# A change to a kernel

A Trainium2 kernel in raw Bass. Each change is traced through the code before it is run; then its result is given, and at the end why.

## The inputs

From the reference program:

~~~python
kernel_name = 'mk_perceiver_d1_seqx_r4_75c85e'
~~~

The reference program's inputs, by name, type and shape:

~~~text
x: float32 [2, 64, 256]
ctx_1024: float32 [2, 1024, 256]
L0_xattn_Wq: float32 [256, 256]
L0_xattn_Wk: float32 [256, 256]
L0_xattn_Wv: float32 [256, 256]
L0_xattn_gru_wih: float32 [768, 256]
L0_xattn_gru_whh: float32 [768, 256]
L0_xattn_gru_bih: float32 [768]
L0_xattn_gru_bhh: float32 [768]
L0_xattn_slot_norm_w: float32 [256]
L0_xattn_input_norm_w: float32 [256]
L0_ffn_Wg: float32 [256, 8]
L0_ffn_bg: float32 [8]
L0_ffn_W1: float32 [8, 256, 1024]
L0_ffn_b1: float32 [8, 1024]
L0_ffn_W2: float32 [8, 1024, 256]
L0_ffn_b2: float32 [8, 256]
L0_ffn_gamma: float32 [256]
L0_ffn_beta: float32 [256]
~~~

## The kernel

This version passes the check below.

~~~python
from contextlib import ExitStack
import concourse.bass as bass
from concourse import mybir
F32 = mybir.dt.float32
U32 = mybir.dt.uint32
ALU = mybir.AluOpType
ACT = mybir.ActivationFunctionType
AX_X = mybir.AxisListType.X
P = 128
PI = 3.1415927410125732
class Steps:
    def __init__(self, sem):
        self.sem, self.base, self.local, self.turn, self.per_turn = sem, 0, 0, None, 0
    def after(self, instruction):
        instruction.then_inc(self.sem, 1)
        self.local += 1
        return self.local
    def count(self, local):
        if self.turn is None:
            return self.base + local
        return self.turn * self.per_turn + (self.base + local)
    def enter(self, turn, per_turn):
        self.base, self.local, self.turn, self.per_turn = self.base + self.local, 0, turn, per_turn
    def leave(self, turns):
        assert self.local == self.per_turn, (self.local, self.per_turn)
        self.base, self.local, self.turn = self.base + turns * self.per_turn, 0, None
def perceiver_layer(nc, x, ctx, attn_w, gru_w, expert_w, cols, rows, b2, out):
    B, M, D = ctx.shape
    T = x.shape[0]
    K = T // B
    C = D // P
    E = expert_w.shape[0]
    MT = M // P
    FC = (expert_w.shape[2] // (2 * C)) // P
    FF = FC * P
    G = 3 * C
    TURNS = 3
    HEADS = 16
    DK = D // HEADS
    RMS_EPS, SUM_EPS, LN_EPS, GATE_EPS = 1e-6, 1e-6, 1e-5, 1e-8
    SCALE = float(D) ** -0.5
    assert T == P and B == 2 and C == 2
    W_SLOT, W_IN = 0, C
    B_IH = 2 * C
    B_HH = B_IH + G
    B1 = B_HH + G
    WG = B1 + E * FC
    NCOLS = WG + C * E
    R_IN, R_BG, R_GAMMA, R_BETA = 0, D, D + E, 2 * D + E
    NROWS = 3 * D + E
    assert cols.shape[1] == NCOLS and rows.shape[1] == NROWS
    with ExitStack() as stack:
        def sb(name, shape, dt=F32):
            return stack.enter_context(nc.sbuf_tensor(name, shape, dt))
        def sem(name):
            return stack.enter_context(nc.semaphore(name))
        bank = [None] * 8
        scores_ps = stack.enter_context(nc.psum_tensor("scores_ps", [P, MT, B, T], F32))
        gates_ps = stack.enter_context(nc.psum_tensor("gates_ps", [P, 4 * C, T], F32))
        for i in range(4):
            bank[i] = scores_ps[:, i * MT // 4:(i + 1) * MT // 4, :, :].rearrange("p t b k -> p (t b k)")
        for i in range(2):
            bank[4 + i] = gates_ps[:, i * 2 * C:(i + 1) * 2 * C, :].rearrange("p g k -> p (g k)")
        for i in (6, 7):
            bank[i] = stack.enter_context(nc.psum_tensor(f"bank{i}", [P, 512], F32))[:, :]
        def inside(area):
            at = [0]
            def place(shape):
                n = 1
                for k in shape[1:]:
                    n *= k
                assert at[0] + n <= area.shape[1]
                view = area[:, at[0]:at[0] + n]
                at[0] += n
                if len(shape) == 3:
                    view = view.rearrange("p (a b) -> p a b", a=shape[1])
                return view
            return place
        w1w2 = sb("w1w2", [P, E, 2 * C * FF])
        ctx_n = sb("ctx_n", [P, B, MT, D + 1])
        ctx_t = sb("ctx_t", [P, C, B * M])
        aw = sb("aw", [P, 3, C, D])
        gw = sb("gw", [P, 2, C, G * P])
        w_qk = sb("w_qk", [P, C, D])
        w_vi = sb("w_vi", [P, C, G * P])
        colv = sb("colv", [P, NCOLS])
        rowv = sb("rowv", [P, NROWS])
        b2s = sb("b2s", [E, D])
        xs = sb("xs", [P, D])
        xn = sb("xn", [P, D])
        ident = sb("ident", [P, P])
        ones = sb("ones", [P, P])
        same_batch = sb("same_batch", [P, P])
        same_slot = sb("same_slot", [P, P])
        slots = sb("slots", [P, C, T])
        attn = sb("attn", [P, MT, B, K])
        neg_max = sb("neg_max", [P, MT, B])
        den = sb("den", [P, MT, B])
        loop_tile = inside(aw[:, :, :, :].rearrange("p w c d -> p (w c d)"))
        sq = loop_tile([P, C, T])
        q_t = loop_tile([P, C, T])
        rz = loop_tile([P, 2 * C, T])
        hh = loop_tile([P, C, T])
        half_slots = loop_tile([P, C, T])
        rh = sb("rh", [P, C, T])
        nn = sb("nn", [P, C, T])
        u_n = sb("u_n", [P, D])
        u_t = sb("u_t", [P, C, T])
        rms = sb("rms", [P, T])
        rrms = sb("rrms", [P, T])
        c_inv = sb("c_inv", [P, 1])
        b_rz = sb("b_rz", [P, 2 * C])
        b_hn = sb("b_hn", [P, C])
        ms = sb("ms", [P, B, MT])
        rms_ctx = sb("rms_ctx", [P, B, MT])
        r_ctx = sb("r_ctx", [P, B, MT])
        st6 = sb("st6", [P, 6])
        mv = sb("mv", [P, 2])
        dev = sb("dev", [P, 1])
        eps = sb("eps", [P, 3])
        rstd = sb("rstd", [P, 1])
        later = inside(ctx_t[:, :, :].rearrange("p c m -> p (c m)"))
        x1 = later([P, D])
        red = later([P, DK])
        mean_h = later([P, 1])
        m_t = sb("m_t", [DK, P])
        ang = later([P, P])
        mixw = later([P, P])
        row_sum = sb("row_sum", [P, 1])
        row_inv = sb("row_inv", [P, 1])
        x2 = later([P, D])
        xf_t = later([P, C, T])
        gl = later([P, E])
        g8 = later([P, 8])
        gneg = later([P, 1])
        gsum = later([P, 1])
        ginv = later([P, 1])
        gtop = later([P, 8])
        gix = sb("gix", [P, 8], U32)
        gixf = later([P, 8])
        iota = sb("iota", [P, E])
        pick = later([P, 2, E])
        cw = later([P, E])
        cw_t = sb("cw_t", [E, P])
        h_t = later([P, 4, T])
        acc = later([P, D])
        fin = later([P, D])
        x_in, cols_in, rows_in, b2_in = sem("x_in"), sem("cols_in"), sem("rows_in"), sem("b2_in")
        aw_in, wih_in, whh_in = sem("aw_in"), sem("wih_in"), sem("whh_in")
        ctx_in = [[sem(f"ctx_in{b}_{h}") for h in range(2)] for b in range(B)]
        expert_in = [sem(f"expert_in{e}") for e in range(E)]
        out_done = sem("out_done")
        pool_step, consts_ready = sem("pool_step"), sem("consts_ready")
        vec_step = sem("vec_step")
        ln_ready = sem("ln_ready")
        eps_ready = sem("eps_ready")
        var_ready = sem("var_ready")
        dev_ready = sem("dev_ready")
        x1n_ready = sem("x1n_ready")
        ctx_sq = sem("ctx_sq")
        ctx_sq_vec = sem("ctx_sq_vec")
        ctx_rms = sem("ctx_rms")
        r_ready = sem("r_ready")
        ctx_n_act, ctx_n_vec = sem("ctx_n_act"), sem("ctx_n_vec")
        pair_t = sem("pair_t")
        pair_act, pair_vec = sem("pair_act"), sem("pair_vec")
        x_t = sem("x_t")
        w_qk_done, w_vi_done = sem("w_qk_done"), sem("w_vi_done")
        w_qk_out = sem("w_qk_out")
        w_vi_vec, w_vi_act = sem("w_vi_vec"), sem("w_vi_act")
        slots_ready = sem("slots_ready")
        sq_ready = sem("sq_ready")
        ssq_ready = sem("ssq_ready")
        rms_ready = sem("rms_ready")
        q_raw = sem("q_raw")
        gh_ready = sem("gh_ready")
        q_ready = sem("q_ready")
        scores_ready = sem("scores_ready")
        max_ready = sem("max_ready")
        exp_ready = sem("exp_ready")
        attn_ready = sem("attn_ready")
        u_raw = sem("u_raw")
        u_n_ready = sem("u_n_ready")
        u_turned = sem("u_turned")
        u_ready = sem("u_ready")
        r_done, z_done = sem("r_done"), sem("z_done")
        xn_done = sem("xn_done")
        r_gate = sem("r_gate")
        z_gate = sem("z_gate")
        n_pre = sem("n_pre")
        n_ready = sem("n_ready")
        slots_back = sem("slots_back")
        red_ready, m_raw, m_ready, ang_raw = sem("red_ready"), sem("m_raw"), sem("m_ready"), sem("ang_raw")
        ang_ready, sin_ready, sin2_ready, mix_exp, mix_ready = (
            sem("ang_ready"), sem("sin_ready"), sem("sin2_ready"), sem("mix_exp"), sem("mix_ready"))
        mixed = sem("mixed")
        xf_ready = sem("xf_ready")
        gate_raw, gate_ready, gate_exp, cw_ready, cw_turned, cw_t_ready, bias2 = (
            sem("gate_raw"), sem("gate_ready"), sem("gate_exp"), sem("cw_ready"), sem("cw_turned"),
            sem("cw_t_ready"), sem("bias2"))
        hidden, gelu_done, down_done, y_ready, y_folded = (
            sem("hidden"), sem("gelu_done"), sem("down_done"), sem("y_ready"), sem("y_folded"))
        fin_ready = sem("fin_ready")
        r_ps = bank[6][:, 0:C * T].rearrange("p (c k) -> p c k", c=C)
        q_ps = bank[6][:, C * T:2 * C * T].rearrange("p (c k) -> p c k", c=C)
        z_ps = gates_ps[:, 0:C, :]
        hn_ps = gates_ps[:, 2 * C:3 * C, :]
        xn_ps = [gates_ps[:, 3 * C, :], q_ps[:, 0, :]]
        u_ps = bank[7][:, 0:D + 1]
        ut_ps = [bank[3 - c][:, 0:T] for c in range(C)]
        ssq_ps = bank[7][:, 512 - T:512]
        GROUPS = 4
        GT = MT // GROUPS
        def group(tile, g):
            return tile[:, g * GT:(g + 1) * GT]
        def own_scores(g):
            v = group(scores_ps, g).rearrange("p t b (h k) -> p t (b h) k", h=B)
            return v[:, :, 0:B * B:B + 1, :]
        pair_banks = [4, 5, 7]
        PAIRS = B * MT // 2
        def context_tile(b, t):
            return ctx_n[:, b, t, 0:D].rearrange("p (c m) -> p c m", c=C)
        def squares_at(b, t):
            o = (b * MT + t) * P
            return ctx_t[:, :, o:o + P]
        def pair_act_count(j):
            return j // 2 + 1
        def pair_vec_count(j):
            return (j + 1) // 2
        block = stack.enter_context(nc.Block())
        @block.sync
        def _(sp):
            sp.dma_start(xs[:, :], x[:, :]).then_inc(x_in, 16)
            sp.dma_start(colv[:, :], cols[:, :]).then_inc(cols_in, 16)
            sp.dma_start(aw[:, :, :, :], attn_w[:, :, :, :]).then_inc(aw_in, 16)
            def load_context(b):
                src = ctx[b].rearrange("(p t) d -> p t d", t=MT)
                for h in range(2):
                    part = slice(h * MT // 2, (h + 1) * MT // 2)
                    sp.dma_start(ctx_n[:, b, part, 0:D], src[:, part, :]).then_inc(ctx_in[b][h], 16)
            load_context(0)
            sp.dma_start(gw[:, 0, :, :], gru_w[:, 0, :, :]).then_inc(wih_in, 16)
            load_context(1)
            sp.dma_start(gw[:, 1, :, :], gru_w[:, 1, :, :]).then_inc(whh_in, 16)
            sp.dma_start(rowv[:, :], rows.to_broadcast([P, NROWS])).then_inc(rows_in, 16)
            sp.dma_start(b2s[:, :], b2[:, :]).then_inc(b2_in, 16)
            for e in range(E):
                sp.dma_start(w1w2[:, e, :], expert_w[e]).then_inc(expert_in[e], 16)
            sp.wait_ge(fin_ready, 1)
            sp.dma_start(out[:, :], fin[:, :]).then_inc(out_done, 16)
            sp.wait_ge(out_done, 16)
        @block.gpsimd
        def _(pool):
            def diagonal(m, base):
                return pool.affine_select(out=m[:, :], in_=m[:, :], compare_op=ALU.not_equal, fill=1.0,
                                          base=base, pattern=[[-1, P]], channel_multiplier=1)
            pool.memset(eps[:, 0:1], RMS_EPS).then_inc(eps_ready, 1)
            pool.memset(eps[:, 1:2], LN_EPS).then_inc(eps_ready, 1)
            pool.memset(eps[:, 2:3], SUM_EPS / P).then_inc(eps_ready, 1)
            pool.memset(ident[:, :], 0.0).then_inc(pool_step, 1)
            pool.wait_ge(pool_step, 1)
            diagonal(ident, 0).then_inc(consts_ready, 1)
            pool.memset(ones[:, :], 1.0).then_inc(consts_ready, 1)
            pool.memset(ctx_n[:, :, :, D:D + 1], 1.0).then_inc(consts_ready, 1)
            pool.memset(same_batch[:, :], 0.0).then_inc(pool_step, 1)
            pool.memset(same_slot[:, :], 0.0).then_inc(pool_step, 1)
            pool.wait_ge(pool_step, 3)
            for b in range(B):
                pool.memset(same_batch[b * K:(b + 1) * K, b * K:(b + 1) * K], 1.0).then_inc(consts_ready, 1)
            pool.wait_ge(consts_ready, 3 + B)
            for i, base in enumerate((0, K, -K)):
                diagonal(same_slot, base).then_inc(pool_step, 1)
                pool.wait_ge(pool_step, 4 + i)
            pool.iota(iota[:, :], pattern=[[1, E]], base=0, channel_multiplier=0,
                      allow_small_or_imprecise_dtypes=True).then_inc(consts_ready, 1)
        CONSTS = 3 + B + 1
        @block.scalar
        def _(act):
            def context_squares(b):
                for t in range(1, MT, 2):
                    act.wait_ge(ctx_in[b][t * 2 // MT], 16)
                    last = act.activation(squares_at(b, t), context_tile(b, t), ACT.Square,
                                          accum_out=ms[:, b, t:t + 1])
                last.then_inc(ctx_sq, 1)
            def context_scale(b):
                act.wait_ge(ctx_sq, b + 1)
                act.wait_ge(ctx_sq_vec, b + 1)
                act.activation(rms_ctx[:, b, :], ms[:, b, :], ACT.Sqrt, scale=1.0 / D, bias=eps[:, 0:1])\
                   .then_inc(ctx_rms, 1)
                act.wait_ge(r_ready, b + 1)
                for t in range(1, MT, 2):
                    act.activation(ctx_n[:, b, t, 0:D], ctx_n[:, b, t, 0:D], ACT.Copy,
                                   scale=r_ctx[:, b, t:t + 1]).then_inc(ctx_n_act, 1)
            def copy_pairs(b):
                for j in range(b * MT // 2, (b + 1) * MT // 2, 2):
                    act.wait_ge(pair_t, j + 1)
                    src = bank[pair_banks[j % 3]].rearrange("p (c m) -> p c m", c=C)
                    act.activation(ctx_t[:, :, j * 2 * P:(j + 1) * 2 * P], src, ACT.Copy).then_inc(pair_act, 1)
            def deviation(n):
                act.wait_ge(var_ready, n)
                act.activation(dev[:, :], mv[:, 1:2], ACT.Sqrt, bias=eps[:, 1:2]).then_inc(dev_ready, 1)
            act.wait_ge(eps_ready, 3)
            deviation(1)
            context_squares(0)
            context_scale(0)
            context_squares(1)
            copy_pairs(0)
            context_scale(1)
            copy_pairs(1)
            act.wait_ge(w_vi_done, 1)
            act.wait_ge(cols_in, 16)
            act.activation(w_vi[:, 0, :], scores_ps[:, 0:3, :, :].rearrange("p t b k -> p (t b k)"),
                           ACT.Copy, scale=colv[:, W_IN:W_IN + 1]).then_inc(w_vi_act, 1)
            with act.Fori(0, TURNS) as turn:
                act.wait_ge(ssq_ready, turn + 1)
                act.activation(rms[:, :], ssq_ps, ACT.Sqrt, scale=1.0 / D, bias=eps[:, 0:1]).then_inc(rms_ready, 1)
                for g in range(GROUPS):
                    act.wait_ge(max_ready, turn * GROUPS + (g + 1))
                    for t in range(g * GT, (g + 1) * GT):
                        for b in range(B):
                            last = act.activation(attn[:, t, b, :], scores_ps[:, t, b, b * K:(b + 1) * K], ACT.Exp,
                                                  bias=neg_max[:, t, b:b + 1], accum_out=den[:, t, b:b + 1])
                        last.then_inc(exp_ready, 1)
                act.wait_ge(r_done, turn + 1)
                for c in range(C):
                    last = act.activation(rz[:, c, :], r_ps[:, c, :], ACT.Tanh, scale=0.5, bias=b_rz[:, c:c + 1])
                last.then_inc(r_gate, 1)
                act.wait_ge(z_done, turn + 1)
                for c in range(C):
                    act.activation(rz[:, C + c, :], z_ps[:, c, :], ACT.Tanh, scale=0.5,
                                   bias=b_rz[:, C + c:C + c + 1]).then_inc(z_gate, 1)
                for c in range(C):
                    act.wait_ge(n_pre, turn * C + (c + 1))
                    act.activation(nn[:, c, :], nn[:, c, :], ACT.Tanh,
                                   bias=colv[:, B_IH + 2 * C + c:B_IH + 2 * C + c + 1]).then_inc(n_ready, 1)
            deviation(2)
            act.wait_ge(ang_ready, 1)
            act.activation(ang[:, :], ang[:, :], ACT.Sin, scale=0.5).then_inc(sin_ready, 1)
            act.wait_ge(sin2_ready, 1)
            act.activation(mixw[:, :], mixw[:, :], ACT.Exp).then_inc(mix_exp, 1)
            deviation(3)
            act.wait_ge(gate_ready, 1)
            act.activation(gl[:, :], gl[:, :], ACT.Exp, bias=gneg[:, 0:1], accum_out=gsum[:, 0:1])\
               .then_inc(gate_exp, 1)
            for n in range(E * FC):
                act.wait_ge(hidden, n + 1)
                if n >= 4:
                    act.wait_ge(down_done, n - 3)
                act.activation(h_t[:, n % 4, :], bank[n % 4][:, 0:T], ACT.Gelu,
                               bias=colv[:, B1 + n:B1 + n + 1]).then_inc(gelu_done, 1)
            deviation(4)
        @block.tensor
        def _(pe):
            pe.wait_ge(eps_ready, 3)
            pe.wait_ge(consts_ready, 3)
            pe.wait_ge(ln_ready, 1)
            for c in range(C):
                last = pe.transpose(q_ps[:, c, :], xn[:, c * P:(c + 1) * P], ident[:, :])
            last.then_inc(x_t, 1)
            pe.wait_ge(aw_in, 16)
            for i in range(C):
                for c in range(C):
                    last = pe.matmul(bank[3][:, i * D:(i + 1) * D], aw[:, 0, c, i * P:(i + 1) * P],
                                     aw[:, 1, c, :], start=(c == 0), stop=(c == C - 1))
            last.then_inc(w_qk_done, 1)
            def turn_pair(j):
                b, t = divmod(2 * j, MT)
                pe.wait_ge(ctx_n_vec, b * MT // 2 + t // 2 + 1)
                pe.wait_ge(ctx_n_act, b * MT // 2 + t // 2 + 1)
                if j >= 3:
                    if (j - 3) % 2:
                        pe.wait_ge(pair_vec, pair_vec_count(j - 3))
                    else:
                        pe.wait_ge(pair_act, pair_act_count(j - 3))
                for c in range(C):
                    for k in range(2):
                        o = (2 * c + k) * P
                        last = pe.transpose(bank[pair_banks[j % 3]][:, o:o + P],
                                            ctx_n[:, b, t + k, c * P:(c + 1) * P], ident[:, :])
                last.then_inc(pair_t, 1)
            def combine(i):
                for g0, g1 in ((0, 2 * C), (2 * C, G)) if i == 0 else ((0, C), (C, G)):
                    at = (i * G + g0) * P
                    dst = bank[at // 512][:, at % 512:at % 512 + (g1 - g0) * P]
                    for c in range(C):
                        last = pe.matmul(dst, aw[:, 2, c, i * P:(i + 1) * P], gw[:, 0, c, g0 * P:g1 * P],
                                         start=(c == 0), stop=(c == C - 1))
                last.then_inc(w_vi_done, 1)
            pe.wait_ge(wih_in, 16)
            combine(0)
            for j in range(PAIRS // 2):
                turn_pair(j)
            combine(1)
            for j in range(PAIRS // 2, PAIRS):
                turn_pair(j)
            pe.wait_ge(whh_in, 16)
            with pe.Fori(0, TURNS) as turn:
                def hidden_gate(gate, dst, c):
                    for i in range(C):
                        g = gate * C + i
                        last = pe.matmul(dst[:, i, :], gw[:, 1, c, g * P:(g + 1) * P], slots[:, c, :],
                                         start=(i == 0 and c == 0), stop=False, skip_group_check=True)
                    return last
                for c in range(C):
                    pe.wait_ge(slots_ready, turn * C + (c + 1))
                    hidden_gate(0, r_ps, c)
                pe.wait_ge(w_qk_out, 1)
                for i in range(C):
                    for c in range(C):
                        last = pe.matmul(q_ps[:, i, :], w_qk[:, c, i * P:(i + 1) * P], slots[:, c, :],
                                         start=False, stop=(c == C - 1), skip_group_check=True)
                last.then_inc(q_raw, 1)
                pe.wait_ge(pair_act, PAIRS // 2)
                pe.wait_ge(pair_vec, PAIRS // 2)
                pe.wait_ge(sq_ready, turn + 1)
                for c in range(C):
                    last = pe.matmul(ssq_ps, ones[:, :], sq[:, c, :], start=(c == 0), stop=(c == C - 1))
                last.then_inc(ssq_ready, 1)
                for c in range(C):
                    last = hidden_gate(2, hn_ps, c)
                last.then_inc(gh_ready, 1)
                for c in range(C):
                    hidden_gate(1, z_ps, c)
                pe.wait_ge(w_vi_act, 1)
                pe.wait_ge(w_vi_vec, 1)
                pe.wait_ge(q_ready, turn + 1)
                for g in range(GROUPS):
                    for t in range(g * GT, (g + 1) * GT):
                        for b in range(B):
                            for c in range(C):
                                o = (b * MT + t) * P
                                last = pe.matmul(scores_ps[:, t, b, :], ctx_t[:, c, o:o + P], q_t[:, c, :],
                                                 start=(c == 0), stop=(c == C - 1))
                    last.then_inc(scores_ready, 1)
                for t in range(MT):
                    pe.wait_ge(attn_ready, turn * MT + (t + 1))
                    for b in range(B):
                        last = pe.matmul(u_ps[b * K:(b + 1) * K, :], attn[:, t, b, :], ctx_n[:, b, t, :],
                                         start=(t == 0), stop=(t == MT - 1), skip_group_check=True)
                    if t == 0:
                        pe.matmul(u_ps[:, D:D + 1], ones[:, :], eps[:, 2:3], start=False, stop=False,
                                  skip_group_check=True)
                last.then_inc(u_raw, 1)
                for c in range(C):
                    pe.wait_ge(u_n_ready, turn * C + (c + 1))
                    pe.transpose(ut_ps[c], u_n[:, c * P:(c + 1) * P], ident[:, :]).then_inc(u_turned, 1)
                def input_gate(i, dst, c, **flags):
                    return pe.matmul(dst, w_vi[:, c, i * P:(i + 1) * P], u_t[:, c, :],
                                     stop=(c == C - 1), skip_group_check=True, **flags)
                for c in range(C):
                    pe.wait_ge(u_ready, turn * C + (c + 1))
                    for i in range(C):
                        last = input_gate(i, r_ps[:, i, :], c, start=False)
                last.then_inc(r_done, 1)
                for i in range(C):
                    for c in range(C):
                        last = input_gate(C + i, z_ps[:, i, :], c, start=False)
                last.then_inc(z_done, 1)
                for i in range(C):
                    if i == 1:
                        pe.wait_ge(r_gate, turn + 1)
                    for c in range(C):
                        last = input_gate(2 * C + i, xn_ps[i], c, start=(i == 1 and c == 0))
                    last.then_inc(xn_done, 1)
            pe.wait_ge(slots_ready, (TURNS + 1) * C)
            for c in range(C):
                last = pe.transpose(bank[6][:, c * P:(c + 1) * P], slots[:, c, :], ident[:, :])
            last.then_inc(slots_back, 1)
            pe.wait_ge(consts_ready, CONSTS)
            pe.wait_ge(red_ready, 1)
            pe.matmul(bank[7][0:DK, 0:P], red[:, :], same_slot[:, :], start=True, stop=True).then_inc(m_raw, 1)
            pe.wait_ge(m_ready, 1)
            pe.matmul(bank[7][:, P:2 * P], m_t[:, :], m_t[:, :], start=True, stop=True).then_inc(ang_raw, 1)
            pe.wait_ge(x1n_ready, 1)
            pe.wait_ge(mix_ready, 1)
            pe.matmul(bank[6][:, 0:D], mixw[:, :], xn[:, :], start=True, stop=True).then_inc(mixed, 1)
            pe.wait_ge(ln_ready, 2)
            for c in range(C):
                last = pe.transpose(bank[7][:, c * T:(c + 1) * T], xn[:, c * P:(c + 1) * P], ident[:, :])
            last.then_inc(x_t, 1)
            pe.wait_ge(xf_ready, 1)
            for c in range(C):
                last = pe.matmul(bank[6][:, 0:E], xf_t[:, c, :], colv[:, WG + c * E:WG + (c + 1) * E],
                                 start=(c == 0), stop=(c == C - 1))
            last.then_inc(gate_raw, 1)
            def up(n):
                e, f = divmod(n, FC)
                if f == 0:
                    pe.wait_ge(expert_in[e], 16)
                if n >= 4:
                    pe.wait_ge(gelu_done, n - 3)
                for c in range(C):
                    last = pe.matmul(bank[n % 4][:, 0:T], w1w2[:, e, c * FF + f * P:c * FF + (f + 1) * P],
                                     xf_t[:, c, :], start=(c == 0), stop=(c == C - 1))
                last.then_inc(hidden, 1)
            def down(n):
                e, f = divmod(n, FC)
                pe.wait_ge(gelu_done, n + 1)
                if f == 0 and e >= 2:
                    pe.wait_ge(y_folded, e - 1)
                o = C * FF + f * D
                last = pe.matmul(bank[4 + e % 2][:, 0:D], h_t[:, n % 4, :], w1w2[:, e, o:o + D],
                                 start=(f == 0), stop=(f == FC - 1))
                last.then_inc(down_done, 1)
            LAG = 2
            for n in range(E * FC + LAG):
                if n < E * FC:
                    up(n)
                if n >= LAG:
                    down(n - LAG)
                if n == 6:
                    pe.wait_ge(cw_ready, 1)
                    pe.transpose(bank[7][0:E, 256:256 + P], cw[:, :], ident[:, :]).then_inc(cw_turned, 1)
                if n == 8:
                    pe.wait_ge(cw_t_ready, 1)
                    pe.wait_ge(b2_in, 16)
                    pe.matmul(bank[6][:, 256:256 + D], cw_t[:, :], b2s[:, :], start=True, stop=True)\
                      .then_inc(bias2, 1)
        @block.vector
        def _(dve):
            steps = Steps(vec_step)
            def step(instruction):
                dve.wait_ge(vec_step, steps.count(steps.after(instruction)))
            def layernorm_stats(src):
                step(dve.bn_stats(st6[:, :], src))
                dve.bn_aggr(mv[:, :], st6[:, :]).then_inc(var_ready, 1)
            def layernorm_scale(n):
                dve.wait_ge(dev_ready, n)
                step(dve.reciprocal(rstd[:, :], dev[:, :]))
            def layernorm(dst, src):
                return dve.tensor_scalar(dst, src, mv[:, 0:1], rstd[:, 0:1], ALU.subtract, ALU.mult)
            dve.wait_ge(x_in, 16)
            layernorm_stats(xs[:, :])
            layernorm_scale(1)
            layernorm(xn[:, :], xs[:, :]).then_inc(ln_ready, 1)
            dve.wait_ge(cols_in, 16)
            step(dve.tensor_tensor(b_rz[:, :], colv[:, B_IH:B_IH + 2 * C], colv[:, B_HH:B_HH + 2 * C], ALU.add))
            dve.tensor_scalar(b_rz[:, :], b_rz[:, :], 0.5, None, ALU.mult)
            dve.tensor_scalar(b_hn[:, :], colv[:, B_HH + 2 * C:B_HH + G], 0.5, None, ALU.mult)
            dve.wait_ge(x_t, 1)
            dve.tensor_copy(slots[:, :, :], q_ps).then_inc(slots_ready, C)
            def context_squares(b):
                for t in range(0, MT, 2):
                    dve.wait_ge(ctx_in[b][t * 2 // MT], 16)
                    last = dve.tensor_tensor_reduce(squares_at(b, t), context_tile(b, t), context_tile(b, t), 1.0, 0.0,
                                                    ALU.mult, ALU.add, ms[:, b, t:t + 1])
                last.then_inc(ctx_sq_vec, 1)
            def context_scale(b):
                dve.wait_ge(ctx_rms, b + 1)
                dve.reciprocal(r_ctx[:, b, :], rms_ctx[:, b, :]).then_inc(r_ready, 1)
                dve.wait_ge(r_ready, b + 1)
                for t in range(0, MT, 2):
                    dve.tensor_scalar(ctx_n[:, b, t, 0:D], ctx_n[:, b, t, 0:D], r_ctx[:, b, t:t + 1], None,
                                      ALU.mult).then_inc(ctx_n_vec, 1)
            def copy_pairs(b):
                for j in range(b * MT // 2 + 1, (b + 1) * MT // 2, 2):
                    dve.wait_ge(pair_t, j + 1)
                    src = bank[pair_banks[j % 3]].rearrange("p (c m) -> p c m", c=C)
                    dve.tensor_copy(ctx_t[:, :, j * 2 * P:(j + 1) * 2 * P], src).then_inc(pair_vec, 1)
            context_squares(0)
            context_scale(0)
            context_squares(1)
            copy_pairs(0)
            context_scale(1)
            copy_pairs(1)
            dve.wait_ge(w_qk_done, 1)
            dve.wait_ge(rows_in, 16)
            for i in range(C):
                last = dve.scalar_tensor_tensor(
                    out=w_qk[:, i, :], in0=bank[3][:, i * D:(i + 1) * D],
                    scalar=colv[:, W_SLOT + i:W_SLOT + i + 1], in1=rowv[:, R_IN:R_IN + D],
                    op0=ALU.mult, op1=ALU.mult)
            last.then_inc(w_qk_out, 1)
            dve.wait_ge(w_vi_done, C)
            dve.wait_ge(w_vi_act, 1)
            dve.tensor_scalar(w_vi[:, 1, :], scores_ps[:, 3:6, :, :].rearrange("p t b k -> p (t b k)"),
                              colv[:, W_IN + 1:W_IN + 2], None, ALU.mult).then_inc(w_vi_vec, 1)
            def per_chunk(col):
                return col.unsqueeze(2).to_broadcast([P, C, T])
            with dve.Fori(0, TURNS) as turn:
                steps.enter(turn, STEPS_PER_TURN)
                dve.wait_ge(slots_ready, (turn + 1) * C)
                dve.tensor_tensor(sq[:, :, :], slots[:, :, :], slots[:, :, :], ALU.mult).then_inc(sq_ready, 1)
                half = steps.after(dve.tensor_scalar(half_slots[:, :, :], slots[:, :, :], 0.5, None, ALU.mult))
                dve.wait_ge(rms_ready, turn + 1)
                step(dve.reciprocal(rrms[:, :], rms[:, :]))
                dve.wait_ge(q_raw, turn + 1)
                dve.scalar_tensor_tensor(out=q_t[:, :, :], in0=q_ps, scalar=SCALE,
                                         in1=rrms[:, :].unsqueeze(1).to_broadcast([P, C, T]),
                                         op0=ALU.mult, op1=ALU.mult).then_inc(q_ready, 1)
                dve.wait_ge(gh_ready, turn + 1)
                step(dve.scalar_tensor_tensor(out=hh[:, :, :], in0=hn_ps, scalar=0.5,
                                              in1=per_chunk(b_hn[:, :]), op0=ALU.mult, op1=ALU.add))
                def maximum(g):
                    dve.wait_ge(scores_ready, turn * GROUPS + (g + 1))
                    dve.tensor_reduce(group(neg_max, g), own_scores(g), AX_X, ALU.max, negate=True)\
                       .then_inc(max_ready, 1)
                def normalise(g):
                    for t in range(g * GT, (g + 1) * GT):
                        dve.wait_ge(exp_ready, turn * MT + (t + 1))
                        step(dve.reciprocal(den[:, t, :], den[:, t, :]))
                        dve.tensor_tensor(attn[:, t, :, :], attn[:, t, :, :],
                                          den[:, t, :].unsqueeze(2).to_broadcast([P, B, K]), ALU.mult)\
                           .then_inc(attn_ready, 1)
                for g in range(GROUPS):
                    maximum(g)
                    if g >= 1:
                        normalise(g - 1)
                normalise(GROUPS - 1)
                dve.wait_ge(u_raw, turn + 1)
                step(dve.reciprocal(c_inv[:, :], u_ps[:, D:D + 1]))
                for c in range(C):
                    dve.tensor_scalar(u_n[:, c * P:(c + 1) * P], u_ps[:, c * P:(c + 1) * P], c_inv[:, 0:1], None,
                                      ALU.mult).then_inc(u_n_ready, 1)
                for c in range(C):
                    dve.wait_ge(u_turned, turn * C + (c + 1))
                    dve.tensor_copy(u_t[:, c, :], ut_ps[c]).then_inc(u_ready, 1)
                dve.wait_ge(r_gate, turn + 1)
                step(dve.scalar_tensor_tensor(out=rh[:, :, :], in0=rz[:, 0:C, :], scalar=1.0, in1=hh[:, :, :],
                                              op0=ALU.add, op1=ALU.mult))
                dve.wait_ge(vec_step, steps.count(half))
                kept = []
                for c in range(C):
                    dve.wait_ge(xn_done, turn * C + (c + 1))
                    dve.tensor_tensor(nn[:, c, :], xn_ps[c], rh[:, c, :], ALU.add).then_inc(n_pre, 1)
                    dve.wait_ge(z_gate, turn * C + (c + 1))
                    kept.append(steps.after(dve.scalar_tensor_tensor(
                        out=half_slots[:, c, :], in0=rz[:, C + c, :], scalar=1.0, in1=half_slots[:, c, :],
                        op0=ALU.add, op1=ALU.mult)))
                for c in range(C):
                    dve.wait_ge(vec_step, steps.count(kept[c]))
                    dve.wait_ge(n_ready, turn * C + (c + 1))
                    step(dve.scalar_tensor_tensor(out=hh[:, c, :], in0=rz[:, C + c, :], scalar=1.0,
                                                  in1=nn[:, c, :], op0=ALU.subtract, op1=ALU.mult))
                    dve.scalar_tensor_tensor(out=slots[:, c, :], in0=hh[:, c, :], scalar=-0.5,
                                             in1=half_slots[:, c, :], op0=ALU.mult, op1=ALU.add)\
                       .then_inc(slots_ready, 1)
            steps.leave(TURNS)
            dve.wait_ge(slots_back, 1)
            step(dve.tensor_tensor(x1[:, :], bank[6][:, 0:D], xs[:, :], ALU.add))
            layernorm_stats(x1[:, :])
            dve.wait_ge(var_ready, 2)
            step(dve.tensor_scalar(mean_h[:, :], mv[:, 0:1], float(HEADS), None, ALU.mult))
            step(dve.tensor_reduce(red[:, :], x1[:, :].rearrange("p (h k) -> p k h", h=HEADS), AX_X, ALU.add))
            layernorm_scale(2)
            dve.tensor_scalar(red[:, :], red[:, :], mean_h[:, 0:1], rstd[:, 0:1], ALU.subtract, ALU.mult)\
               .then_inc(red_ready, 1)
            layernorm(xn[:, :], x1[:, :]).then_inc(x1n_ready, 1)
            dve.wait_ge(m_raw, 1)
            dve.tensor_scalar(m_t[:, :], bank[7][0:DK, 0:P], 1.0 / (B * HEADS), None, ALU.mult).then_inc(m_ready, 1)
            dve.wait_ge(ang_raw, 1)
            dve.tensor_scalar(ang[:, :], bank[7][:, P:2 * P], PI, -PI, ALU.min, ALU.max).then_inc(ang_ready, 1)
            dve.wait_ge(sin_ready, 1)
            dve.tensor_tensor(mixw[:, :], ang[:, :], ang[:, :], ALU.mult).then_inc(sin2_ready, 1)
            dve.wait_ge(consts_ready, CONSTS)
            dve.wait_ge(mix_exp, 1)
            dve.tensor_tensor_reduce(mixw[:, :], mixw[:, :], same_batch[:, :], 1.0, 0.0, ALU.mult, ALU.add,
                                     row_sum[:, :]).then_inc(mix_ready, 1)
            dve.wait_ge(mix_ready, 1)
            step(dve.reciprocal(row_inv[:, :], row_sum[:, :]))
            dve.wait_ge(mixed, 1)
            step(dve.scalar_tensor_tensor(out=x2[:, :], in0=bank[6][:, 0:D], scalar=row_inv[:, 0:1],
                                          in1=x1[:, :], op0=ALU.mult, op1=ALU.add))
            layernorm_stats(x2[:, :])
            layernorm_scale(3)
            layernorm(xn[:, :], x2[:, :]).then_inc(ln_ready, 1)
            dve.wait_ge(x_t, 2)
            dve.tensor_copy(xf_t[:, :, :], bank[7][:, 0:C * T].rearrange("p (c k) -> p c k", c=C))\
               .then_inc(xf_ready, 1)
            dve.wait_ge(gate_raw, 1)
            step(dve.tensor_tensor(gl[:, :], bank[6][:, 0:E], rowv[:, R_BG:R_BG + E], ALU.add))
            dve.tensor_reduce(gneg[:, :], gl[:, :], AX_X, ALU.max, negate=True).then_inc(gate_ready, 1)
            dve.wait_ge(gate_exp, 1)
            step(dve.reciprocal(ginv[:, :], gsum[:, :]))
            step(dve.tensor_scalar(gl[:, :], gl[:, :], ginv[:, 0:1], None, ALU.mult))
            step(dve.max(g8[:, :], gl[:, :]))
            step(dve.max_index(gix[:, :], g8[:, :], gl[:, :]))
            step(dve.tensor_copy(gixf[:, :], gix[:, :]))
            step(dve.tensor_scalar(gtop[:, 0:1], g8[:, 0:1], g8[:, 1:2], GATE_EPS, ALU.add, ALU.add))
            step(dve.reciprocal(gtop[:, 1:2], gtop[:, 0:1]))
            step(dve.tensor_scalar(gtop[:, 2:4], g8[:, 0:2], gtop[:, 1:2], None, ALU.mult))
            for i in range(2):
                step(dve.tensor_scalar(pick[:, i, :], iota[:, :], gixf[:, i:i + 1], gtop[:, 2 + i:3 + i],
                                       ALU.is_equal, ALU.mult))
            dve.tensor_tensor(cw[:, :], pick[:, 0, :], pick[:, 1, :], ALU.add).then_inc(cw_ready, 1)
            dve.wait_ge(cw_turned, 1)
            dve.tensor_copy(cw_t[:, :], bank[7][0:E, 256:256 + P]).then_inc(cw_t_ready, 1)
            dve.wait_ge(bias2, 1)
            dve.tensor_tensor(x2[:, :], x2[:, :], rowv[:, R_BETA:R_BETA + D], ALU.add)
            step(dve.tensor_copy(acc[:, :], bank[6][:, 256:256 + D]))
            dve.wait_ge(cw_ready, 1)
            for e in range(E):
                dve.wait_ge(down_done, FC * (e + 1))
                dve.scalar_tensor_tensor(out=acc[:, :], in0=bank[4 + e % 2][:, 0:D], scalar=cw[:, e:e + 1],
                                         in1=acc[:, :], op0=ALU.mult, op1=ALU.add).then_inc(y_folded, 1)
                dve.wait_ge(y_folded, e + 1)
            layernorm_stats(acc[:, :])
            dve.wait_ge(var_ready, 4)
            dve.scalar_tensor_tensor(out=acc[:, :], in0=acc[:, :], scalar=mv[:, 0:1], in1=rowv[:, R_GAMMA:R_GAMMA + D],
                                     op0=ALU.subtract, op1=ALU.mult)
            layernorm_scale(4)
            dve.scalar_tensor_tensor(out=fin[:, :], in0=acc[:, :], scalar=rstd[:, 0:1], in1=x2[:, :],
                                     op0=ALU.mult, op1=ALU.add).then_inc(fin_ready, 1)
STEPS_PER_TURN = 17
def kernel(**inputs):
    import numpy as np
    import concourse.bacc as bacc
    from concourse.bass_utils import run_bass_kernel_spmd
    a = {k: np.asarray(v) for k, v in inputs.items()}
    B, K, D = a["x"].shape
    C = D // P
    E = a["L0_ffn_Wg"].shape[1]
    FF = a["L0_ffn_W1"].shape[2]
    def chunked(w):
        return w.reshape(-1, P, w.shape[-1]).transpose(1, 0, 2)
    def column(v):
        return v.reshape(-1, P).T
    x = a["x"].reshape(B * K, D)
    attn_w = np.stack([chunked(a[f"L0_xattn_W{n}"]) for n in "qkv"], axis=1)
    gru_w = np.stack([chunked(a[f"L0_xattn_gru_w{n}h"].T) for n in "ih"], axis=1)
    w1 = a["L0_ffn_W1"].reshape(E, C, P, FF).transpose(0, 2, 1, 3).reshape(E, P, C * FF)
    w2 = a["L0_ffn_W2"].reshape(E, FF // P, P, D).transpose(0, 2, 1, 3).reshape(E, P, C * FF)
    expert_w = np.concatenate([w1, w2], axis=2)
    cols = np.concatenate(
        [column(a["L0_xattn_slot_norm_w"]), column(a["L0_xattn_input_norm_w"]), column(a["L0_xattn_gru_bih"]),
         column(a["L0_xattn_gru_bhh"]), column(a["L0_ffn_b1"].reshape(-1)),
         chunked(a["L0_ffn_Wg"]).reshape(P, C * E)], axis=1)
    rows = np.concatenate([a["L0_xattn_input_norm_w"], a["L0_ffn_bg"], a["L0_ffn_gamma"], a["L0_ffn_beta"]])[None]
    arrays = {"in_x": x, "in_ctx": a["ctx_1024"], "in_attn_w": attn_w, "in_gru_w": gru_w,
              "in_expert_w": expert_w, "in_cols": cols, "in_rows": rows, "in_b2": a["L0_ffn_b2"]}
    arrays = {k: np.ascontiguousarray(v) for k, v in arrays.items()}
    nc = bacc.Bacc("TRN2", target_bir_lowering=False, num_devices=1)
    args = [nc.dram_tensor(n, v.shape, mybir.dt.from_np(v.dtype), kind="ExternalInput").ap()
            for n, v in arrays.items()]
    out = nc.dram_tensor("out", x.shape, F32, kind="ExternalOutput").ap()
    perceiver_layer(nc, *args, out)
    r = run_bass_kernel_spmd(nc, [arrays], core_ids=[0])
    return r.results[0]["out"].reshape(B, K, D)
~~~

## The check

Each version is built for the chip and then run in the instruction-level simulator with its race detector on. The run must end, and the outputs must be finite and agree with the reference within bounds. A version can fail by a data race, a semaphore race, a deadlock, NaN or inf, wrong values, a read of memory that it has not written, or a refusal by the build. The simulator fills memory that was never written with NaN and refuses most reads of bytes that still belong to an earlier tile.

## Change 1, to the kernel above

~~~diff
--- before.py
+++ after.py
@@ -46,8 +46,8 @@
     B1 = B_HH + G
     WG = B1 + E * FC
     NCOLS = WG + C * E
-    R_IN, R_BG, R_GAMMA, R_BETA = 0, D, D + E, 2 * D + E
-    NROWS = 3 * D + E
+    R_BG, R_GAMMA, R_BETA = 0, E, D + E
+    NROWS = 2 * D + E
     assert cols.shape[1] == NCOLS and rows.shape[1] == NROWS
     with ExitStack() as stack:
         def sb(name, shape, dt=F32):
@@ -146,7 +146,7 @@
         acc = later([P, D])
         fin = later([P, D])
         x_in, cols_in, rows_in, b2_in = sem("x_in"), sem("cols_in"), sem("rows_in"), sem("b2_in")
-        aw_in, wih_in, whh_in = sem("aw_in"), sem("wih_in"), sem("whh_in")
+        wqk_in, wv_in, wih_in, whh_in = sem("wqk_in"), sem("wv_in"), sem("wih_in"), sem("whh_in")
         ctx_in = [[sem(f"ctx_in{b}_{h}") for h in range(2)] for b in range(B)]
         expert_in = [sem(f"expert_in{e}") for e in range(E)]
         out_done = sem("out_done")
@@ -227,18 +227,21 @@
             return j // 2 + 1
         def pair_vec_count(j):
             return (j + 1) // 2
+        def combined(i):
+            return ((bank[2 * i], slice(0, 512)), (bank[2 * i + 1][:, 0:G * P - 512], slice(512, G * P)))
         block = stack.enter_context(nc.Block())
         @block.sync
         def _(sp):
             sp.dma_start(xs[:, :], x[:, :]).then_inc(x_in, 16)
             sp.dma_start(colv[:, :], cols[:, :]).then_inc(cols_in, 16)
-            sp.dma_start(aw[:, :, :, :], attn_w[:, :, :, :]).then_inc(aw_in, 16)
+            sp.dma_start(aw[:, 0:2, :, :], attn_w[:, 0:2, :, :]).then_inc(wqk_in, 16)
             def load_context(b):
                 src = ctx[b].rearrange("(p t) d -> p t d", t=MT)
                 for h in range(2):
                     part = slice(h * MT // 2, (h + 1) * MT // 2)
                     sp.dma_start(ctx_n[:, b, part, 0:D], src[:, part, :]).then_inc(ctx_in[b][h], 16)
             load_context(0)
+            sp.dma_start(aw[:, 2, :, :], attn_w[:, 2, :, :]).then_inc(wv_in, 16)
             sp.dma_start(gw[:, 0, :, :], gru_w[:, 0, :, :]).then_inc(wih_in, 16)
             load_context(1)
             sp.dma_start(gw[:, 1, :, :], gru_w[:, 1, :, :]).then_inc(whh_in, 16)
@@ -303,14 +306,15 @@
             deviation(1)
             context_squares(0)
             context_scale(0)
+            copy_pairs(0)
             context_squares(1)
-            copy_pairs(0)
             context_scale(1)
-            copy_pairs(1)
             act.wait_ge(w_vi_done, 1)
             act.wait_ge(cols_in, 16)
-            act.activation(w_vi[:, 0, :], scores_ps[:, 0:3, :, :].rearrange("p t b k -> p (t b k)"),
-                           ACT.Copy, scale=colv[:, W_IN:W_IN + 1]).then_inc(w_vi_act, 1)
+            for src, cols_of in combined(0):
+                last = act.activation(w_vi[:, 0, cols_of], src, ACT.Copy, scale=colv[:, W_IN:W_IN + 1])
+            last.then_inc(w_vi_act, 1)
+            copy_pairs(1)
             with act.Fori(0, TURNS) as turn:
                 act.wait_ge(ssq_ready, turn + 1)
                 act.activation(rms[:, :], ssq_ps, ACT.Sqrt, scale=1.0 / D, bias=eps[:, 0:1]).then_inc(rms_ready, 1)
@@ -357,7 +361,7 @@
             for c in range(C):
                 last = pe.transpose(q_ps[:, c, :], xn[:, c * P:(c + 1) * P], ident[:, :])
             last.then_inc(x_t, 1)
-            pe.wait_ge(aw_in, 16)
+            pe.wait_ge(wqk_in, 16)
             for i in range(C):
                 for c in range(C):
                     last = pe.matmul(bank[3][:, i * D:(i + 1) * D], aw[:, 0, c, i * P:(i + 1) * P],
@@ -379,17 +383,17 @@
                                             ctx_n[:, b, t + k, c * P:(c + 1) * P], ident[:, :])
                 last.then_inc(pair_t, 1)
             def combine(i):
-                for g0, g1 in ((0, 2 * C), (2 * C, G)) if i == 0 else ((0, C), (C, G)):
-                    at = (i * G + g0) * P
-                    dst = bank[at // 512][:, at % 512:at % 512 + (g1 - g0) * P]
+                for dst, cols_of in combined(i):
                     for c in range(C):
-                        last = pe.matmul(dst, aw[:, 2, c, i * P:(i + 1) * P], gw[:, 0, c, g0 * P:g1 * P],
+                        last = pe.matmul(dst, aw[:, 2, c, i * P:(i + 1) * P], gw[:, 0, c, cols_of],
                                          start=(c == 0), stop=(c == C - 1))
                 last.then_inc(w_vi_done, 1)
+            for j in range(PAIRS // 2):
+                turn_pair(j)
+            pe.wait_ge(wv_in, 16)
             pe.wait_ge(wih_in, 16)
             combine(0)
-            for j in range(PAIRS // 2):
-                turn_pair(j)
+            pe.wait_ge(w_qk_out, 1)
             combine(1)
             for j in range(PAIRS // 2, PAIRS):
                 turn_pair(j)
@@ -404,9 +408,7 @@
                 for c in range(C):
                     pe.wait_ge(slots_ready, turn * C + (c + 1))
                     hidden_gate(0, r_ps, c)
-                pe.wait_ge(w_qk_out, 1)
-                for i in range(C):
-                    for c in range(C):
+                    for i in range(C):
                         last = pe.matmul(q_ps[:, i, :], w_qk[:, c, i * P:(i + 1) * P], slots[:, c, :],
                                          start=False, stop=(c == C - 1), skip_group_check=True)
                 last.then_inc(q_raw, 1)
@@ -423,7 +425,7 @@
                     hidden_gate(1, z_ps, c)
                 pe.wait_ge(w_vi_act, 1)
                 pe.wait_ge(w_vi_vec, 1)
-                pe.wait_ge(q_ready, turn + 1)
+                pe.wait_ge(q_ready, turn * C + C)
                 for g in range(GROUPS):
                     for t in range(g * GT, (g + 1) * GT):
                         for b in range(B):
@@ -559,35 +561,35 @@
                     dve.tensor_copy(ctx_t[:, :, j * 2 * P:(j + 1) * 2 * P], src).then_inc(pair_vec, 1)
             context_squares(0)
             context_scale(0)
+            copy_pairs(0)
+            dve.wait_ge(w_qk_done, 1)
+            for i in range(C):
+                last = dve.tensor_scalar(w_qk[:, i, :], bank[3][:, i * D:(i + 1) * D],
+                                         colv[:, W_SLOT + i:W_SLOT + i + 1], SCALE, ALU.mult, ALU.mult)
+            last.then_inc(w_qk_out, 1)
             context_squares(1)
-            copy_pairs(0)
             context_scale(1)
+            def square_slots():
+                dve.tensor_tensor(sq[:, :, :], slots[:, :, :], slots[:, :, :], ALU.mult).then_inc(sq_ready, 1)
+            dve.wait_ge(w_vi_done, C)
+            dve.wait_ge(slots_ready, C)
+            square_slots()
             copy_pairs(1)
-            dve.wait_ge(w_qk_done, 1)
-            dve.wait_ge(rows_in, 16)
-            for i in range(C):
-                last = dve.scalar_tensor_tensor(
-                    out=w_qk[:, i, :], in0=bank[3][:, i * D:(i + 1) * D],
-                    scalar=colv[:, W_SLOT + i:W_SLOT + i + 1], in1=rowv[:, R_IN:R_IN + D],
-                    op0=ALU.mult, op1=ALU.mult)
-            last.then_inc(w_qk_out, 1)
-            dve.wait_ge(w_vi_done, C)
-            dve.wait_ge(w_vi_act, 1)
-            dve.tensor_scalar(w_vi[:, 1, :], scores_ps[:, 3:6, :, :].rearrange("p t b k -> p (t b k)"),
-                              colv[:, W_IN + 1:W_IN + 2], None, ALU.mult).then_inc(w_vi_vec, 1)
+            for src, cols_of in combined(1):
+                last = dve.tensor_scalar(w_vi[:, 1, cols_of], src, colv[:, W_IN + 1:W_IN + 2], None, ALU.mult)
+            last.then_inc(w_vi_vec, 1)
             def per_chunk(col):
                 return col.unsqueeze(2).to_broadcast([P, C, T])
             with dve.Fori(0, TURNS) as turn:
                 steps.enter(turn, STEPS_PER_TURN)
                 dve.wait_ge(slots_ready, (turn + 1) * C)
-                dve.tensor_tensor(sq[:, :, :], slots[:, :, :], slots[:, :, :], ALU.mult).then_inc(sq_ready, 1)
                 half = steps.after(dve.tensor_scalar(half_slots[:, :, :], slots[:, :, :], 0.5, None, ALU.mult))
                 dve.wait_ge(rms_ready, turn + 1)
                 step(dve.reciprocal(rrms[:, :], rms[:, :]))
                 dve.wait_ge(q_raw, turn + 1)
-                dve.scalar_tensor_tensor(out=q_t[:, :, :], in0=q_ps, scalar=SCALE,
-                                         in1=rrms[:, :].unsqueeze(1).to_broadcast([P, C, T]),
-                                         op0=ALU.mult, op1=ALU.mult).then_inc(q_ready, 1)
+                for c in range(C):
+                    dve.scalar_tensor_tensor(out=q_t[:, c, :], in0=q_ps[:, c, :], scalar=colv[:, W_IN + c:W_IN + c + 1],
+                                             in1=rrms[:, :], op0=ALU.mult, op1=ALU.mult).then_inc(q_ready, 1)
                 dve.wait_ge(gh_ready, turn + 1)
                 step(dve.scalar_tensor_tensor(out=hh[:, :, :], in0=hn_ps, scalar=0.5,
                                               in1=per_chunk(b_hn[:, :]), op0=ALU.mult, op1=ALU.add))
@@ -627,14 +629,19 @@
                     kept.append(steps.after(dve.scalar_tensor_tensor(
                         out=half_slots[:, c, :], in0=rz[:, C + c, :], scalar=1.0, in1=half_slots[:, c, :],
                         op0=ALU.add, op1=ALU.mult)))
-                for c in range(C):
-                    dve.wait_ge(vec_step, steps.count(kept[c]))
+                parts = []
+                for c in range(C):
                     dve.wait_ge(n_ready, turn * C + (c + 1))
-                    step(dve.scalar_tensor_tensor(out=hh[:, c, :], in0=rz[:, C + c, :], scalar=1.0,
-                                                  in1=nn[:, c, :], op0=ALU.subtract, op1=ALU.mult))
+                    parts.append(steps.after(dve.scalar_tensor_tensor(
+                        out=hh[:, c, :], in0=rz[:, C + c, :], scalar=1.0, in1=nn[:, c, :],
+                        op0=ALU.subtract, op1=ALU.mult)))
+                for c in range(C):
+                    dve.wait_ge(vec_step, steps.count(max(kept[c], parts[c])))
                     dve.scalar_tensor_tensor(out=slots[:, c, :], in0=hh[:, c, :], scalar=-0.5,
                                              in1=half_slots[:, c, :], op0=ALU.mult, op1=ALU.add)\
                        .then_inc(slots_ready, 1)
+                dve.wait_ge(slots_ready, (turn + 2) * C)
+                square_slots()
             steps.leave(TURNS)
             dve.wait_ge(slots_back, 1)
             step(dve.tensor_tensor(x1[:, :], bank[6][:, 0:D], xs[:, :], ALU.add))
@@ -667,6 +674,7 @@
             dve.wait_ge(x_t, 2)
             dve.tensor_copy(xf_t[:, :, :], bank[7][:, 0:C * T].rearrange("p (c k) -> p c k", c=C))\
                .then_inc(xf_ready, 1)
+            dve.wait_ge(rows_in, 16)
             dve.wait_ge(gate_raw, 1)
             step(dve.tensor_tensor(gl[:, :], bank[6][:, 0:E], rowv[:, R_BG:R_BG + E], ALU.add))
             dve.tensor_reduce(gneg[:, :], gl[:, :], AX_X, ALU.max, negate=True).then_inc(gate_ready, 1)
@@ -725,7 +733,7 @@
         [column(a["L0_xattn_slot_norm_w"]), column(a["L0_xattn_input_norm_w"]), column(a["L0_xattn_gru_bih"]),
          column(a["L0_xattn_gru_bhh"]), column(a["L0_ffn_b1"].reshape(-1)),
          chunked(a["L0_ffn_Wg"]).reshape(P, C * E)], axis=1)
-    rows = np.concatenate([a["L0_xattn_input_norm_w"], a["L0_ffn_bg"], a["L0_ffn_gamma"], a["L0_ffn_beta"]])[None]
+    rows = np.concatenate([a["L0_ffn_bg"], a["L0_ffn_gamma"], a["L0_ffn_beta"]])[None]
     arrays = {"in_x": x, "in_ctx": a["ctx_1024"], "in_attn_w": attn_w, "in_gru_w": gru_w,
               "in_expert_w": expert_w, "in_cols": cols, "in_rows": rows, "in_b2": a["L0_ffn_b2"]}
     arrays = {k: np.ascontiguousarray(v) for k, v in arrays.items()}
~~~

### Trace

1. Hunks in order.
 - Row layout: `R_IN` goes; `NROWS = 2 * D + E`.
 - `aw_in` splits into `wqk_in` and `wv_in`.
 - New `combined(i)`: i=0 uses banks 0, 1; i=1 uses banks 2, 3.
 - sync: `aw[:, 0:2]` and `aw[:, 2]` load separately.
 - scalar: `copy_pairs(0)` precedes `context_squares(1)`; the `w_vi[:, 0]` copies precede `copy_pairs(1)`.
 - tensor: `wqk_in` wait; `combine` uses the new banks; pairs 0..3 come before both combines; `w_qk_out` moves ahead of `combine(1)`; q matmuls move into the slots loop; `q_ready` threshold becomes `turn * C + C`.
 - vector: `w_qk` by `tensor_scalar` with SCALE; `square_slots` before the loop and at each turn's end; `q_t` in C parts; `parts` list before the slots update.
 - `rows_in` wait moves to the gate; host `rows` loses its first piece.

2. Row layout. The host gives bg (E), gamma (D), beta (D), so offsets 0, E, D+E and width 2D+E agree with the assert. The first remaining read is `rowv[:, R_BG:R_BG + E]`, preceded by `dve.wait_ge(rows_in, 16)`; gamma and beta are read later on the same engine.

3. Input semaphores. The w_qk matmuls read `aw[:, 0]` and `aw[:, 1]` after `wqk_in` 16, the value of one DMA. `combine` reads `aw[:, 2]` after `wv_in` 16 and `gw[:, 0]` after `wih_in` 16. Each semaphore has one DMA, so partial counts cannot mix. No reader of `aw_in` remains.

4. Bank geometry, with D=256, M=1024, MT=8, G=6. `scores_ps` is 2048 floats in banks 0 to 3. combined(0) is bank 0 columns 0:512 and bank 1 columns 0:256; combined(1) is the same in banks 2, 3. The moving slices are 512 and 256 wide and match. `G * P - 512` is 256. Each matmul output stays in one bank. Each dst opens with `start=(c == 0)` and is the only open group in its bank.

5. Does `combine(1)` overwrite the w_qk product in bank 3? That product fills all 512 columns. PE executes `pe.wait_ge(w_qk_out, 1)` first, and the increment sits on the last of two DVE reads. Does the dropped DVE wait on `w_vi_act` expose a collision? ACT reads banks 0 and 1, DVE reads 2 and 3, so no bank is shared. The first score write waits on both `w_vi_act` and `w_vi_vec`. Closed.

6. Deadlock walk.
 - PE: w_qk product, pairs 0..3, combine(0), combine(1), pairs 4..7.
 - Pair 3 waits `pair_act` 1, produced by ACT j=0 after `pair_t` 1. DVE copies j=1 and j=3 after `pair_t` 2 and 4, then makes w_qk with `w_qk_done` already reachable.
 - combine(1) needs only w_qk, which DVE issues before `context_squares(1)`.
 - `context_scale(1)` needs ACT and DVE squares; neither has a PE wait in front of it except the finished batch 0 ones.
 - ACT then waits `w_vi_done` 1, DVE waits 2; both combines precede pair 4 on PE.
 - Pair 4: `ctx_n_vec` 5, `ctx_n_act` 5, `pair_vec` 1. Pair 5: `pair_act` 2. Pair 6: `pair_vec` 2. Pair 7: `pair_act_count(4)` = 3, met by ACT j=4. Totals 4 and 4 meet `PAIRS // 2`.
 No cycle found.

7. Scratch in `ctx_t`. The squares of (b, t) use columns (8b+t)*128. Batch 0 copies cover 0:1024, batch 1 squares 1024:2048, so the new overlap in time is disjoint in bytes. Can ACT's j=0 copy overwrite a DVE square of t=0 in flight? Its `pair_t` follows `ctx_n_vec`, which follows `ctx_rms`, which follows `ctx_sq_vec`. For batch 1 the same chain with count 2 holds, and ACT squares under DVE's j=5 copy are covered by `ctx_sq` 2.

8. `sq` lives in `aw[:, 0, 0, :]`. The early `square_slots()` writes it while PE may still read weights? DVE has waited `w_qk_done` and `w_vi_done` 2, after every `aw` matmul; the DMAs into it are ordered through PE. `slots_ready` C covers the RAW on slots.
 At a turn's end, the write to `sq` follows `rms_ready` turn+1, hence the ssq matmul that read the old value. Values: the end-of-turn wait is `(turn + 2) * C` = 4, 6, 8, and `slots_ready` reaches 2+2*3 = 8. `sq_ready` becomes 1 before the loop, then 2, 3, 4; PE waits 1, 2, 3. The fourth write has no reader and no later tenant in `aw`.

9. Bank 6 flags. Turn start: r c=0 i=0 has start and clears the bank bits. r i=1 and both q c=0 outputs find clear bits and overwrite. At c=1 `hidden_gate` passes start False, so r and q accumulate. This agrees with the Trainium skill's PSUM page: first_mm only on the first matmul issued in that bank and quadrant, the groups taking disjoint columns. `last` at `q_raw` is the q matmul i=1, c=1. `w_qk` is ready by the earlier wait.

10. The riskiest new write: in turn 1 PE writes `q_ps[:, 0]` after only `slots_ready` 3, while `xn_ps[1]` is that same PSUM. Is the DVE read of `xn_ps[1]` complete? slots c=0 is now issued after the `n_ready` wait for c=1 (value 2), which follows ACT's tanh after `n_pre` 2, and `n_pre` 2 is on that very read. So slots_ready 3 implies the read finished. Turn 2 repeats with 4 and slots_ready 5. ACT's `r_ps` reads are before `r_gate`. Closed for bytes and for bank.

11. Steps. Per turn: half 1, rrms 1, hh 1, normalise 8, c_inv 1, rh 1, kept 2, parts 2 = 17, matching `STEPS_PER_TURN`. `max(kept[c], parts[c])` is parts[c], 16 or 17. Count 16 can only be met after the 15 earlier increments and parts[0], all posted by this strict FIFO engine, so both kept values and hh c=0 are done. The hh write needs old `rh` reads finished: the `step` on rh waited. The half_slots reads are covered by the same count. At the next turn, writes to half_slots and hh follow `slots_ready` (turn+2)*C.
 slots overwrite: PE's hidden matmuls precede `z_done`, which precedes the z gates; the earlier square read finished before ssq.

12. q arithmetic. Old: slot weight and input weight in `w_qk`, then SCALE*rrms. New: slot weight*SCALE in `w_qk`; q_t chunk c is multiplied by `colv[:, W_IN + c]`, entry c*128+p, exactly q's partition index. Same product. Operands: one PSUM input, `[P,1]` scalar, SBUF `rrms` of [P,T]; legal. `q_ready` gains 2 per turn, PE waits 2, 4, 6. `tensor_scalar` with pointer plus immediate is the form used for gtop. `colv` was waited through `cols_in`.

13. Weighing. The riskiest access is the early q write over `xn_ps[1]`, closed by the DVE `n_ready` wait for c=1 preceding the first slots update. Counts, banks, flags and scratch reuse all agree; no fault was found. Residual risk is in detector treatment of same-engine pairs. The forecast is a pass.

Verdict before the run: it passes the check (chance of passing: 92 in 100).

### Result

The version passed the check.

## Why change 1 passed

A near version failed with a data race:

~~~text
RaceCondition: Single-core race (core 0)
READ(rowv) without proper synchronization with prior op WRITE(rowv) that updates rows_in to 16, but this READ only waited on rows_in >= 0. The prior op is SDMA packets on HWDGE queue of SP (qSPDynamicHW) engines 0,1,2,3,4,5,6,7,8,9,10,11,12,13,14,15 (#10 on engine 0).
Prior Instruction I-62 :  SP DMACopy out=[dt.float32@rowv_set:[[520, 128], [1, 520]]] in=[dt.float32@in_rows_set:[[0, 128], [1, 520]]] queue=qSPDynamicHW mode=Copy oob_is_err=True cce_op=AluOpType.bypass single_packet=False ant_dge_precooked=True  update:S[rows_in]+=16
[cut]
~~~

From that version to this one:

~~~diff
--- before.py
+++ after.py
@@ -675,4 +675,5 @@
             dve.tensor_copy(xf_t[:, :, :], bank[7][:, 0:C * T].rearrange("p (c k) -> p c k", c=C))\
                .then_inc(xf_ready, 1)
+            dve.wait_ge(rows_in, 16)
             dve.wait_ge(gate_raw, 1)
             step(dve.tensor_tensor(gl[:, :], bank[6][:, 0:E], rowv[:, R_BG:R_BG + E], ALU.add))
~~~

Removing the input-norm weights from `rowv` removed its early reader, and the wait that stood there, `dve.wait_ge(rows_in, 16)` before the `w_qk` products, went too. In the kernel before change 1 that one wait also covered every later read of `rowv` on the vector engine: bias, beta and gamma. This version places it again ahead of `gl`'s add, the first remaining reader in that engine's program.

The near version differs by that single line. Its message says the read of `rowv` "only waited on rows_in >= 0" against the DMA that adds 16. The printed rows of 520 floats fit `2 * D + E` with D = 256 and E = 8. The message names no reader; likely it is `tensor_tensor(gl...)` on `rowv[:, R_BG:R_BG + E]`. The waits on `x_t` and `gate_raw` trace back to other inputs, and no printed wait but this one names `rows_in`.

The rule comes from the message and agrees with the Trainium skill's DMA page: only the full increment shows that the data has landed, and completion is not FIFO per issuing engine. On a chip the near version could therefore add stale bytes; not run.

The other tight place is the early q write over `xn_ps[1]`. It holds because both `n_ready` waits now precede the first `slots` update.

The trace in hindsight. The forecast was right. Step 2 decided the point the near version breaks: it put "`dve.wait_ge(rows_in, 16)`" before the first remaining read. Step 10 closed the other tight place: values 3 and 5 of `slots_ready` imply that `n_pre` reached 2 and 4. Recounted: 17 steps per turn, with kept at 14 and 15 and parts at 16 and 17; pair waits `pair_vec` 1 and 2, `pair_act` 1, 2 and 3; `slots_ready` up to 8; `q_ready` 2, 4, 6.
One clause of step 6 is false as written: on the vector engine the batch 1 squares also stand behind `dve.wait_ge(w_qk_done, 1)`, a PE wait that is not one of batch 0's. PE meets it before pair 0, so the step's finding of no cycle stands. 
Step 11 rests on increments posting in order from a FIFO queue; the pass settles that for the checker only. The pass also settles step 13's doubt about same-engine pairs for the checker.

To carry over. When an edit removes the first reader of a DMA-loaded buffer together with its wait, check that every remaining reader of that buffer still has a wait on that DMA's own semaphore in front of it, on its own engine or on another engine whose later signal it waits for, since waits on other DMAs need not order it.
